# A change to a kernel

A Trainium2 kernel in Tile for eight cores. Each change is traced through the code before it is run; then its result is given, and at the end why.

## The inputs

From the reference program:

~~~python
kernel_name = 'mk_seq_preln_d2_jaxref_r8_c324db'
~~~

The reference program's inputs, by name, type and shape, before any split over the cores:

~~~text
L0_attn_x: bfloat16 [4, 512, 128]
L0_attn_W_in: bfloat16 [128, 128]
L0_attn_b_in: bfloat16 [128]
L0_attn_log_A: bfloat16 [128]
L0_attn_B_vec: bfloat16 [128]
L0_attn_C: bfloat16 [128, 128]
L0_attn_D: bfloat16 [128]
L0_ffn_w_gate: bfloat16 [352, 128]
L0_ffn_w_up: bfloat16 [352, 128]
L0_ffn_w_down: bfloat16 [128, 352]
L1_attn_Wq: bfloat16 [128, 1024]
L1_attn_Wk: bfloat16 [128, 1024]
L1_attn_Wv: bfloat16 [128, 1024]
L1_attn_pre_proj: bfloat16 [16, 16]
L1_attn_post_proj: bfloat16 [16, 16]
L1_attn_mem_k: bfloat16 [16, 16, 64]
L1_attn_mem_v: bfloat16 [16, 16, 64]
L1_attn_Wo: bfloat16 [1024, 128]
L1_attn_bo: bfloat16 [128]
L1_ffn_w12: bfloat16 [8, 256, 128]
L1_ffn_w3: bfloat16 [8, 128, 128]
L1_ffn_shared_w1: bfloat16 [512, 128]
L1_ffn_shared_w2: bfloat16 [512, 128]
L1_ffn_shared_w3: bfloat16 [128, 512]
L1_ffn_router_w: bfloat16 [8, 128]
L1_ffn_expert_bias: bfloat16 [8]
~~~

## The kernel

This version passes the check below.

~~~python
from contextlib import ExitStack
from statistics import NormalDist
import numpy as np
import concourse.bass as bass
import concourse.tile as tile
from concourse import mybir
from concourse.kernels.custom_comms.mesh import (
    tile_mesh_allgather_device,
    tile_mesh_alltoall_device,
)
F32 = mybir.dt.float32
BF = mybir.dt.bfloat16
F16 = mybir.dt.float16
I32 = mybir.dt.int32
ALU = mybir.AluOpType
AF = mybir.ActivationFunctionType
AX = mybir.AxisListType
NEG = -30000.0
GROUPS = [list(range(8))]
EPS = 1e-5
EVALS = 5
VH = {3: 8, 2: 6, 1: 5, 0: 4}
REACH = 200.0
def input_shard_spec():
    return {
        "L0_attn_x": (("core_a", "core_b"), None, None),
        "L1_attn_pre_proj": (None, ("hbm", "core_a", "core_b")),
        "L1_attn_post_proj": (("hbm", "core_a", "core_b"), None),
    }
def _row_table():
    nd = NormalDist()
    t = np.zeros((128, 21), np.float32)
    for r in range(4):
        for p in range(128):
            i = 128 * r + p
            n = i + 1
            if n + 16 <= 64:
                t[p, r], t[p, 4 + r] = -1.0, 1.0
            else:
                z = nd.inv_cdf(min(max(1 - 54.0 / n, 0.03), 0.97))
                t[p, r], t[p, 4 + r] = 0.5 * z, 0.5 * REACH / (n * nd.pdf(z))
    t[:, 8] = [0.0 if p + 17 <= 64 else 1.0 for p in range(128)]
    t[:, 9:18] = np.arange(9)
    return t
def kernel(tc: tile.TileContext, ins: dict, outs: list) -> None:
    nc = tc.nc
    out = outs[0]
    V, S, G, T = nc.vector, nc.scalar, nc.gpsimd, nc.tensor
    with ExitStack() as st:
        cp = st.enter_context(tc.sbuf_pool(name="const", bufs=1))
        pa = st.enter_context(tc.psum_pool(name="pa", bufs=3))
        pst = st.enter_context(tc.psum_pool(name="pst", bufs=3))
        pcc = st.enter_context(tc.psum_pool(name="pcc", bufs=2))
        fst = ExitStack()
        fp = fst.enter_context(tc.sbuf_pool(name="front", bufs=1))
        wk = fst.enter_context(tc.sbuf_pool(name="work", bufs=2))
        def psA(shape, dt=F32):
            return pa.tile(shape, dt, tag="a", name="psa")
        def psS(shape, dt=F32):
            return pst.tile(shape, dt, tag="s", name="pss")
        def psC(shape, dt=F32):
            return pcc.tile(shape, dt, tag="c", name="psc")
        def load(name, shape, src, eng=None, dt=BF, pool=None):
            t = (pool or fp).tile(shape, dt, name=name)
            (eng or nc.sync).dma_start(out=t[:], in_=src)
            return t
        xin = fp.tile([128, 4, 128], BF, name="xin")
        xsrc = ins["L0_attn_x"][0].rearrange("(t p) d -> p t d", p=128)
        nc.sync.dma_start(out=xin[:, 0:2], in_=xsrc[:, 0:2])
        nc.scalar.dma_start(out=xin[:, 2:4], in_=xsrc[:, 2:4])
        wgu_b = fp.tile([128, 6, 128], BF, name="wgu_b")
        wg, wu = ins["L0_ffn_w_gate"], ins["L0_ffn_w_up"]
        nc.scalar.dma_start(out=wgu_b[:, 0:2, :], in_=wg[0:256].rearrange("(c p) d -> p c d", p=128))
        nc.scalar.dma_start(out=wgu_b[0:96, 2, :], in_=wg[256:352])
        win_b = load("win_b", [128, 128], ins["L0_attn_W_in"][:, :])
        vecs = fp.tile([128, 8], BF, name="vecs")
        for i, n in enumerate(["L0_attn_b_in", "L0_attn_B_vec", "L0_attn_log_A"]):
            nc.sync.dma_start(out=vecs[:, i : i + 1], in_=ins[n][:].unsqueeze(1))
        nc.sync.dma_start(out=wgu_b[96:128, 2, :], in_=wu[0:32])
        nc.sync.dma_start(out=wgu_b[:, 3:5, :], in_=wu[32:288].rearrange("(c p) d -> p c d", p=128))
        nc.sync.dma_start(out=wgu_b[0:64, 5, :], in_=wu[288:352])
        c_b = load("c_b", [128, 128], ins["L0_attn_C"][:, :])
        drow = load("drow", [128, 128], ins["L0_attn_D"][:].partition_broadcast(128))
        wd_b = load("wd_b", [128, 352], ins["L0_ffn_w_down"][:, :])
        wk_b = load("wk_b", [128, 1024], ins["L1_attn_Wk"][:, :], nc.scalar)
        wq_b = load("wq_b", [128, 1024], ins["L1_attn_Wq"][:, :])
        preall = load("preall", [128, 16, 2], ins["L1_attn_pre_proj"].rearrange("h k -> (h k)").partition_broadcast(128).rearrange("p (h k) -> p h k", h=16))
        mk_b = load("mk_b", [16, 16, 64], ins["L1_attn_mem_k"].rearrange("h m d -> m h d"))
        postall = load("postall", [128, 2, 16], ins["L1_attn_post_proj"].rearrange("h k -> (h k)").partition_broadcast(128).rearrange("p (h k) -> p h k", h=2))
        wo_b = load("wo_b", [128, 8, 128], ins["L1_attn_Wo"][:, :].rearrange("(c p) d -> p c d", p=128))
        wv_b = load("wv_b", [128, 1024], ins["L1_attn_Wv"][:, :])
        tab_d = nc.inline_tensor(_row_table(), name="row_table")
        tab = cp.tile([128, 21], F32, name="tab")
        nc.sync.dma_start(out=tab[:], in_=tab_d[:, :])
        mv_b = load("mv_b", [16, 16, 64], ins["L1_attn_mem_v"].rearrange("h m d -> m h d"))
        nc.sync.dma_start(out=vecs[:, 3:4], in_=ins["L1_attn_bo"][:].unsqueeze(1))
        ebrow = load("ebrow", [128, 8], ins["L1_ffn_expert_bias"][:].partition_broadcast(128), pool=cp)
        rw_b = load("rw_b", [8, 128], ins["L1_ffn_router_w"][:, :])
        w12_b = load("w12_b", [128, 16, 128], ins["L1_ffn_w12"].rearrange("e (c p) d -> p (e c) d", p=128))
        w3_b = load("w3_b", [128, 8, 128], ins["L1_ffn_w3"].rearrange("e p h -> p e h"))
        sw_b = fp.tile([128, 8, 128], BF, name="sw_b")
        nc.sync.dma_start(out=sw_b[:, 0:4, :], in_=ins["L1_ffn_shared_w1"].rearrange("(c p) d -> p c d", p=128))
        nc.sync.dma_start(out=sw_b[:, 4:8, :], in_=ins["L1_ffn_shared_w2"].rearrange("(c p) d -> p c d", p=128))
        sw3_b = load("sw3_b", [128, 512], ins["L1_ffn_shared_w3"][:, :])
        half = V.partition_id() % 2
        grp = V.partition_id() // 2
        mhalf = cp.tile([128, 40], F32, name="mhalf")
        G.memset(mhalf[:, 0:8], -0.5)
        G.memset(mhalf[:, 8:40], 0.5)
        idf = cp.tile([128, 128], F32, name="idf")
        G.memset(idf[:], 0.0)
        G.affine_select(out=idf[:], in_=idf[:], compare_op=ALU.not_equal, fill=1.0, base=0, pattern=[[-1, 128]], channel_multiplier=1)
        cmask = cp.tile([128, 128], BF, name="cmask")
        G.memset(cmask[:], 0.0)
        G.affine_select(out=cmask[:], in_=cmask[:], compare_op=ALU.is_ge, fill=NEG, base=0, pattern=[[-1, 128]], channel_multiplier=1)
        ones = cp.tile([128, 2], BF, name="ones")
        G.memset(ones[:], 1.0)
        idb = cp.tile([128, 128], BF, name="idb")
        S.copy(out=idb[:], in_=idf[:])
        idh = cp.tile([128, 128], F16, name="idh")
        S.copy(out=idh[:], in_=idf[:])
        win = fp.tile([128, 128], F32, name="win")
        S.copy(out=win[:], in_=win_b[:])
        cmat = fp.tile([128, 128], F32, name="cmat")
        S.copy(out=cmat[:], in_=c_b[:])
        vf = cp.tile([128, 8], F32, name="vf")
        warm = cp.tile([128, 4], F32, name="warm")
        S.activation(out=warm[:, 0:1], in_=mhalf[:, 0:1], func=AF.Silu)
        def layernorm(pool, xs, dst, n):
            stt = pool.tile([128, n, 6], F32, tag="ln_st", name="ln_st")
            mv = pool.tile([128, n, 2], F32, tag="ln_mv", name="ln_mv")
            for i in range(n):
                V.bn_stats(out=stt[:, i, :], in_=xs[i])
                V.bn_aggr(out=mv[:, i, :], in_=stt[:, i, :])
            rs = pool.tile([128, n], F32, tag="ln_rs", name="ln_rs")
            G.tensor_scalar(out=rs[:], in0=mv[:, :, 1], scalar1=EPS, scalar2=None, op0=ALU.add)
            pw = G.tensor_tensor(out=rs[:], in0=rs[:], in1=mhalf[:, 0:n], op=ALU.pow)
            for i in range(n):
                nrm = V.tensor_scalar(out=dst[i], in0=xs[i], scalar1=mv[:, i, 0:1], scalar2=rs[:, i : i + 1], op0=ALU.subtract, op1=ALU.mult)
            return pw, nrm
        def quant(x, q, p, nb, tag, bufs=1, last=None):
            n = nb * 16
            am = wk.tile([128, nb], F32, tag=tag + "am", name="q_am")[0:p]
            sc = wk.tile([128, nb], F32, tag=tag + "sc", name="q_sc")[0:p]
            rs = wk.tile([128, nb], F32, tag=tag + "rs", name="q_rs")[0:p]
            v = wk.tile([128, n], F32, tag=tag + "v", name="q_v", bufs=bufs)[0:p]
            e = wk.tile([128, n], F32, tag=tag + "e", name="q_e", bufs=bufs)[0:p]
            x3 = x.rearrange("p (b j) -> p b j", j=16)
            V.tensor_reduce(out=am, in_=x3, axis=AX.X, op=ALU.max, apply_absolute_value=True)
            V.tensor_scalar(out=sc, in0=am, scalar1=1.0 / 6.0, scalar2=1e-12, op0=ALU.mult, op1=ALU.max)
            V.reciprocal(out=rs, in_=sc)
            V.tensor_scalar(out=rs, in0=rs, scalar1=1.0 - 2.0**-22, scalar2=None, op0=ALU.mult)
            b3 = lambda a: a.unsqueeze(2).to_broadcast([p, nb, 16])
            r3 = lambda a: a.rearrange("p (b j) -> p b j", j=16)
            V.tensor_tensor(out=r3(v), in0=x3, in1=b3(rs), op=ALU.mult)
            V.tensor_scalar(out=e.bitcast(I32), in0=v.bitcast(I32), scalar1=0x7F800000, scalar2=None, op0=ALU.bitwise_and)
            V.tensor_scalar(out=e, in0=e, scalar1=1.0, scalar2=1.5 * 2.0**22, op0=ALU.max, op1=ALU.mult)
            V.tensor_tensor(out=v, in0=v, in1=e, op=ALU.add)
            V.tensor_tensor(out=v, in0=v, in1=e, op=ALU.subtract)
            return (last or V).tensor_tensor(out=r3(q), in0=r3(v), in1=b3(sc), op=ALU.mult)
        def transp4(src, dst, eng, n=4):
            ps = psA([128, 128 * n])
            for t in range(n):
                T.transpose(ps[:, 128 * t : 128 * t + 128], src[:, t, :], idf[:])
            eng(out=dst, in_=ps[:])
        xn = fp.tile([128, 4, 128], F32, name="xn", tag="n")
        ln1, xn_done = layernorm(wk, [xin[:, t, :] for t in range(4)], [xn[:, t, :] for t in range(4)], 4)
        xres = cp.tile([128, 512], F32, name="xres")
        pay2 = fp.tile([128, 384], F32, name="pay2")
        with tc.issue_after(ln1.ins):
            G.memset(vf[:, 7:8], float(np.e))
            G.tensor_copy(out=vf[:, 0:3], in_=vecs[:, 0:3])
            G.tensor_tensor(out=vf[:, 4:5], in0=vf[:, 7:8], in1=vf[:, 2:3], op=ALU.pow)
            G.tensor_scalar(out=vf[:, 5:6], in0=vf[:, 4:5], scalar1=-1.0, scalar2=None, op0=ALU.mult)
            G.memset(xres[:], 0.0)
            G.memset(pay2[:, 256:384], 0.0)
        xnT = fp.tile([128, 512], F32, name="xnT", tag="nT")
        transp4(xn, xnT[:], S.copy)
        ps = psA([128, 512])
        T.matmul(ps[:], lhsT=win[:], rhs=xnT[:], start=True, stop=True)
        bT = fp.tile([128, 512], F32, name="bT")
        V.tensor_scalar(out=bT[:], in0=ps[:], scalar1=vf[:, 0:1], scalar2=vf[:, 1:2], op0=ALU.add, op1=ALU.mult)
        hT = fp.tile([128, 512], F32, name="hT")
        V.tensor_tensor_scan(out=hT[:], data0=vf[:, 5:6].to_broadcast([128, 512]), data1=bT[:], initial=0.0, op0=ALU.mult, op1=ALU.add)
        xd = fp.tile([128, 4, 128], F32, name="xd")
        G.tensor_tensor(out=xd[:], in0=xn[:], in1=drow[:].unsqueeze(1).to_broadcast([128, 4, 128]), op=ALU.mult)
        G.tensor_tensor(out=xd[:], in0=xd[:], in1=xin[:], op=ALU.add)
        hTh = fp.tile([128, 256], F32, name="hTh")
        V.tensor_copy(out=hTh[:], in_=hT[:, bass.ds(half * 256, 256)])
        x1 = fp.tile([128, 2, 128], F32, name="x1")
        ps = psA([128, 2, 128])
        for t in range(2):
            T.matmul(ps[:, t, :], lhsT=hTh[:, 128 * t : 128 * t + 128], rhs=cmat[:], start=True, stop=True)
        V.tensor_tensor(out=x1[:], in0=ps[:], in1=xd[:, bass.ds(half * 2, 2), :], op=ALU.add)
        n1 = fp.tile([128, 2, 128], F32, name="n1")
        ln2, _ = layernorm(wk, [x1[:, t, :] for t in range(2)], [n1[:, t, :] for t in range(2)], 2)
        G.memset(wgu_b[64:128, 5, :], 0.0)
        wgu_q = fp.tile([128, 6, 128], F32, name="wgu_q")
        with tc.issue_after(xn_done.ins):
            for h in range(2):
                sl = slice(3 * h, 3 * h + 3)
                quant(wgu_b[:, sl].rearrange("p a b -> p (a b)"), wgu_q[:, sl].rearrange("p a b -> p (a b)"), 128, 24, "wg", last=G)
        wguT = fp.tile([128, 704], F32, name="wguT")
        for h in range(2):
            ps = psS([128, 384])
            for j in range(3):
                T.transpose(ps[:, 128 * j : 128 * j + 128], wgu_q[:, 3 * h + j, :], idf[:])
            w = 384 if h == 0 else 320
            S.copy(out=wguT[:, 384 * h : 384 * h + w], in_=ps[:, 0:w])
        preb = fp.tile([128, 8, 2], F32, name="preb")
        postb = fp.tile([128, 8, 2], F32, name="postb")
        with tc.issue_after(ln1.ins):
            for s in range(2):
                sl = slice(64 * s, 64 * s + 64)
                G.tensor_copy(out=preb[sl], in_=preall[sl, :, :].rearrange("p (c s) k -> p s c k", s=2)[:, s])
                G.tensor_copy(out=postb[sl], in_=postall[sl, :, :].rearrange("p h (c s) -> p s c h", s=2)[:, s])
        def transp_b(dst, srcs, width, eng):
            for h in (0, 4):
                ps = psS([128, 4, width], BF)
                for c, a in enumerate(srcs[h : h + 4]):
                    T.transpose(ps[:, c, :], a, idb[0 : a.shape[0], 0 : a.shape[0]])
                eng(out=dst[:, h : h + 4], in_=ps[:])
        def scaled(name, src, w, prj, n):
            d = fp.tile([128, 8, 2, w], F32, name=name)
            for c in range(0, 8, n):
                sc = G.tensor_tensor(out=d[:, c : c + n], in0=src[:, c : c + n, :].unsqueeze(2).to_broadcast([128, n, 2, w]), in1=prj[:, c : c + n, :].unsqueeze(3).to_broadcast([128, n, 2, w]), op=ALU.mult)
            return d, sc
        def gather(name, src, w):
            every = fp.tile([128, 8, w], F32, name=name + "all")
            tile_mesh_allgather_device(tc, every[:], src[:], "R p f -> S p R f", replica_groups=GROUPS)
            return every[:].rearrange("p (g s) f -> p s g f", s=2)[:, bass.ds(half, 1)]
        wkT = fp.tile([128, 8, 128], BF, name="wkT")
        transp_b(wkT, [wk_b[:, 128 * c : 128 * c + 128] for c in range(8)], 128, S.copy)
        wqT = fp.tile([128, 8, 128], F32, name="wqT")
        transp_b(wqT, [wq_b[:, 128 * c : 128 * c + 128] for c in range(8)], 128, lambda out, in_: S.mul(out=out, in_=in_, mul=0.125))
        mkT = fp.tile([128, 8, 16], BF, name="mkT")
        mkf = mk_b[:].rearrange("m h d -> m (h d)")
        transp_b(mkT, [mkf[:, 128 * c : 128 * c + 128] for c in range(8)], 16, S.copy)
        wks, _ = scaled("wks", wkT, 128, preb, 2)
        mks, mks_done = scaled("mks", mkT, 16, preb, 8)
        xq = fp.tile([128, 2, 128], F32, name="xq")
        xqT = fp.tile([128, 256], F32, name="xqT")
        xq_done = quant(n1[:].rearrange("p a b -> p (a b)"), xq[:].rearrange("p a b -> p (a b)"), 128, 16, "xq")
        transp4(xq, xqT[:], S.copy, n=2)
        wd_q = fp.tile([128, 352], F32, name="wd_q")
        with tc.issue_after(xq_done.ins):
            quant(wd_b[:], wd_q[:], 128, 22, "wd")
        wdT = fp.tile([128, 3, 128], F32, name="wdT")
        ps = psS([128, 3, 128])
        for j, w in enumerate((128, 128, 96)):
            T.transpose(ps[0:w, j, :], wd_q[:, 128 * j : 128 * j + w], idf[:])
        S.copy(out=wdT[:, 0:2, :], in_=ps[:, 0:2, :])
        S.copy(out=wdT[0:96, 2, :], in_=ps[0:96, 2, :])
        x2 = fp.tile([128, 2, 128], F32, name="x2")
        hqs = []
        for t in range(2):
            pg = psA([128, 352])
            T.matmul(pg[:], lhsT=xqT[:, 128 * t : 128 * t + 128], rhs=wguT[:, 0:352], start=True, stop=True)
            pu = psA([128, 352])
            pu_done = T.matmul(pu[:], lhsT=xqT[:, 128 * t : 128 * t + 128], rhs=wguT[:, 352:704], start=True, stop=True)
            sl = wk.tile([128, 352], F32, tag="th", name="th")
            hh = wk.tile([128, 352], F32, tag="hh", name="hh")
            hq = wk.tile([128, 352], F32, tag="hq", name="hq")
            S.activation(out=sl[:], in_=pg[:], func=AF.Silu)
            V.tensor_tensor(out=hh[:], in0=sl[:], in1=pu[:], op=ALU.mult)
            quant(hh[:], hq[:], 128, 22, "hq", bufs=2)
            hqs.append(hq)
        S.activation(out=warm[:, 1:2], in_=sl[:, 0:1], func=AF.Exp, scale=0.0)
        with tc.issue_after(pu_done.ins):
            pay = fp.tile([128, 288], F32, name="pay")
            ps = psC([128, 256])
            for c in range(8):
                T.matmul(ps[:], lhsT=wqT[:, c, :], rhs=wks[:, c], start=(c == 0), stop=(c == 7))
            S.copy(out=pay[:, 0:256], in_=ps[:])
            ps = psC([128, 32])
            for c in range(8):
                T.matmul(ps[:], lhsT=wqT[:, c, :], rhs=mks[:, c], start=(c == 0), stop=(c == 7))
            S.copy(out=pay[:, 256:288], in_=ps[:])
            mp4 = cp.tile([128, 4, 288], F32, name="mp4")
            V.tensor_copy(out=mp4[:].unsqueeze(1), in_=gather("pay", pay, 288))
        for t in range(2):
            hq = hqs[t]
            ps = psA([128, 3, 128])
            for j, w in enumerate((128, 128, 96)):
                T.transpose(ps[0:w, j, :], hq[:, 128 * j : 128 * j + w], idf[:])
            hqT = wk.tile([128, 3, 128], F32, tag="hqT", name="hqT")
            S.copy(out=hqT[:, 0:2, :], in_=ps[:, 0:2, :])
            hq_done = S.copy(out=hqT[0:96, 2, :], in_=ps[0:96, 2, :])
            pd = psA([128, 128])
            for j, w in enumerate((128, 128, 96)):
                T.matmul(pd[:], lhsT=hqT[0:w, j, :], rhs=wdT[0:w, j, :], start=(j == 0), stop=(j == 2))
            V.tensor_tensor(out=x2[:, t, :], in0=pd[:], in1=x1[:, t, :], op=ALU.add)
        n2 = fp.tile([128, 2, 128], F32, name="n2")
        ln3, _ = layernorm(wk, [x2[:, t, :] for t in range(2)], [n2[:, t, :] for t in range(2)], 2)
        n2L = fp.tile([128, 256], F32, name="n2L")
        transp4(n2, n2L[:], S.copy, n=2)
        n2all = fp.tile([128, 8, 256], F32, name="n2all")
        tile_mesh_allgather_device(tc, n2all[:], n2L[:], "R p f -> S p R f", replica_groups=GROUPS)
        n2T = cp.tile([128, 512], F32, name="n2T")
        V.tensor_copy(out=n2T[:].rearrange("p (s f) -> p s f", s=2), in_=n2all[:, bass.ds(grp * 2, 2), :])
        G.tensor_copy(out=vf[:, 3:4], in_=vecs[:, 3:4])
        ps = psA([128, 256])
        for t in range(2):
            T.transpose(ps[:, 128 * t : 128 * t + 128], x2[:, t, :], idf[:])
        V.tensor_scalar(out=xres[:, bass.ds(half * 256, 256)], in0=ps[:], scalar1=vf[:, 3:4], scalar2=None, op0=ALU.add)
        with tc.issue_after(hq_done.ins):
            wvT = fp.tile([128, 8, 128], F32, name="wvT")
            transp_b(wvT, [wv_b[:, 128 * c : 128 * c + 128] for c in range(8)], 128, S.copy)
            mvT = fp.tile([128, 8, 16], BF, name="mvT")
            mvf = mv_b[:].rearrange("m h d -> m (h d)")
            transp_b(mvT, [mvf[:, 128 * c : 128 * c + 128] for c in range(8)], 16, S.copy)
            wof = fp.tile([128, 8, 128], F32, name="wof")
            S.copy(out=wof[:], in_=wo_b[:])
            with tc.issue_after(mks_done.ins):
                wos, _ = scaled("wos", wo_b, 128, postb, 2)
                mvs, _ = scaled("mvs", mvT, 16, postb, 8)
            ps = psC([128, 256])
            for c in range(8):
                T.matmul(ps[:], lhsT=wvT[:, c, :], rhs=wos[:, c], start=(c == 0), stop=(c == 7))
            S.copy(out=pay2[:, 0:256], in_=ps[:])
            ps = psC([32, 128])
            for c in range(8):
                T.matmul(ps[:], lhsT=mvs[:, c], rhs=wof[:, c, :], start=(c == 0), stop=(c == 7))
            S.copy(out=pay2[0:32, 256:384], in_=ps[:])
            nr4 = cp.tile([128, 4, 384], F32, name="nr4")
            V.tensor_copy(out=nr4[:].unsqueeze(1), in_=gather("pay2", pay2, 384))
            def transp_w(name, srcs):
                n = len(srcs)
                d = cp.tile([128, n, 128], BF, name=name)
                for i in range(0, n, 4):
                    m = min(4, n - i)
                    ps = psS([128, m, 128], BF)
                    for j in range(m):
                        T.transpose(ps[:, j, :], srcs[i + j], idb[:])
                    S.copy(out=d[:, i : i + m, :], in_=ps[:])
                return d
            w12T = transp_w("w12T", [w12_b[:, i, :] for i in range(16)])
            w3T = transp_w("w3T", [w3_b[:, i, :] for i in range(8)])
            swT = transp_w("swT", [sw_b[:, i, :] for i in range(8)])
            sw3T = transp_w("sw3T", [sw3_b[:, 128 * i : 128 * i + 128] for i in range(4)])
            rwT = cp.tile([128, 8], F32, name="rwT")
            ps = psS([128, 8], BF)
            T.transpose(ps[:], rw_b[:], idb[0:8, 0:8])
            S.copy(out=rwT[:], in_=ps[:])
        fst.close()
        ast = ExitStack()
        ap = ast.enter_context(tc.sbuf_pool(name="attn", bufs=1, reuse_waits="tile"))
        aw = ast.enter_context(tc.sbuf_pool(name="attnw", bufs=2, reuse_waits="tile"))
        qT = ap.tile([128, 8, 512], F32, name="qT")
        qn = pa.tile([128, 4, 8], F32, tag="a", name="qn")
        for k in range(8):
            ps = psS([128, 512])
            T.matmul(ps[:], lhsT=mp4[:, k // 2, 128 * (k % 2) : 128 * (k % 2) + 128], rhs=n2T[:], start=True, stop=True)
            V.tensor_copy(out=qT[:, k, :], in_=ps[:])
            sq = aw.tile([128, 512], BF, tag="sq", name="sq")
            S.activation(out=sq[:], in_=ps[:], func=AF.Square)
            for r in range(4):
                T.matmul(qn[:, r, k : k + 1], lhsT=sq[:, 128 * r : 128 * r + 128], rhs=ones[:, 0:1], start=True, stop=True)
        q2 = ap.tile([128, 4, 8], F32, name="q2")
        V.tensor_copy(out=q2[:], in_=qn[:])
        sg = ap.tile([128, 4, 8], F32, name="sg")
        V.tensor_scalar(out=sg[:].bitcast(I32), in0=q2[:].bitcast(I32), scalar1=1, scalar2=None, op0=ALU.logical_shift_right)
        V.tensor_scalar(out=sg[:].bitcast(I32), in0=sg[:].bitcast(I32), scalar1=0x1FBD1DF5, scalar2=None, op0=ALU.add)
        rg = ap.tile([128, 4, 8], F32, name="rg")
        V.reciprocal(out=rg[:], in_=sg[:])
        V.tensor_tensor(out=rg[:], in0=rg[:], in1=q2[:], op=ALU.mult)
        V.tensor_tensor(out=sg[:], in0=sg[:], in1=rg[:], op=ALU.add)
        part = ap.tile([128, 512], F32, name="part")
        flags = ap.tile([128, 4, 8], F32, name="flags")
        cn = psC([128, 4, 8, 16])
        yps = psC([128, 4, 128])
        E, D, TH, MSK, ST = {}, {}, {}, {}, {}
        def build(r):
            W = 128 * (r + 1)
            WT = W + 16
            x = ap.tile([128, 2, 8], F32, name=f"x{r}")
            lo = ap.tile([128, 2, 8], F32, name=f"lo{r}")
            hi = ap.tile([128, 2, 8], F32, name=f"hi{r}")
            ST[r] = x, lo, hi
            reach = ap.tile([128, 8], F32, name=f"rc{r}")
            G.tensor_scalar(out=x[:, 0], in0=sg[:, r, :], scalar1=tab[:, r : r + 1], scalar2=None, op0=ALU.mult)
            G.tensor_scalar(out=reach[:], in0=sg[:, r, :], scalar1=tab[:, 4 + r : 5 + r], scalar2=None, op0=ALU.mult)
            G.tensor_tensor(out=lo[:, 0], in0=x[:, 0], in1=reach[:], op=ALU.subtract)
            G.tensor_tensor(out=hi[:, 0], in0=x[:, 0], in1=reach[:], op=ALU.add)
            G.memset(lo[:, 1], 60.0 + REACH)
            G.memset(hi[:, 1], 60.0 - REACH)
            e = E[r] = ap.tile([128, 8, WT], F32, name=f"e{r}")
            d = D[r] = ap.tile([128, 8, WT], F16, name=f"d{r}")
            MSK[r] = ap.tile([128, 8, WT], F16, name=f"msk{r}")
            nm = ap.tile([128, 8], F32, name=f"nm{r}")
            nw = ap.tile([128, 8], F32, name=f"nw{r}")
            pm = psA([128, 8, 16])
            T.matmul(pm[:], lhsT=n2T[:, 128 * r : 128 * r + 128], rhs=mp4[:, :, 256:288].rearrange("p g f -> p g f"), start=True, stop=True)
            V.tensor_reduce(out=nm[:], in_=pm[:], axis=AX.X, op=ALU.max, negate=True)
            S.copy(out=d[:, :, 0:16], in_=pm[:])
            for k in range(8):
                sp = psS([128, 512])
                T.matmul(sp[:, 0:W], lhsT=qT[:, k, 128 * r : 128 * r + 128], rhs=n2T[:, 0:W], start=True, stop=False)
                T.matmul(sp[:, W - 128 : W], lhsT=idb[:], rhs=cmask[:], start=False, stop=True)
                V.tensor_reduce(out=nw[:, k : k + 1], in_=sp[:, 0:W], axis=AX.X, op=ALU.max, negate=True)
                S.copy(out=d[:, k, 16:WT], in_=sp[:, 0:W])
                V.tensor_tensor(out=nm[:, k : k + 1], in0=nm[:, k : k + 1], in1=nw[:, k : k + 1], op=ALU.min)
                S.activation(out=e[:, k, 16:WT], in_=sp[:, 0:W], func=AF.Exp, bias=nm[:, k : k + 1])
            V.tensor_tensor(out=e[:, :, 0:16], in0=pm[:], in1=nm[:].unsqueeze(2).to_broadcast([128, 8, 16]), op=ALU.add)
            S.activation(out=e[:, :, 0:16], in_=e[:, :, 0:16], func=AF.Exp)
        def evaluate(r, it):
            WT = 128 * (r + 1) + 16
            d = D[r]
            x, lo, hi = ST[r]
            msk = MSK[r]
            last = it == EVALS - 1
            nk = 8 if last else VH[r]
            acc = aw.tile([128, 8], F32, tag=f"acc{r}", name="acc")
            for k in range(nk, 8):
                junk = aw.tile([128, 528], F16, tag="junk", name="junk")
                S.activation(out=junk[:, 0:WT], in_=d[:, k, :], func=AF.Sign, scale=-1.0, bias=x[:, 0, k : k + 1], accum_out=acc[:, k : k + 1])
            for k in range(nk):
                V.tensor_scalar(out=msk[:, k, :], in0=d[:, k, :], scalar1=x[:, 0, k : k + 1], scalar2=None, op0=ALU.is_lt if last else ALU.is_ge)
            n = WT // 16
            for c in range(n):
                T.matmul(cn[:, r, 0:nk], lhsT=idh[:], rhs=msk[:, 0:nk, 16 * c : 16 * c + 16], start=(c == 0), stop=(c == n - 1))
            V.tensor_reduce(out=x[:, 1, 0:nk], in_=cn[:, r, 0:nk], axis=AX.X, op=ALU.add)
            if nk < 8:
                V.tensor_scalar(out=x[:, 1, nk:8], in0=acc[:, nk:8], scalar1=-0.5, scalar2=0.5 * WT, op0=ALU.mult, op1=ALU.add)
            def small(name, dt=F32, w=8):
                return aw.tile([128, w], dt, tag=f"{name}{r}", name=name)
            dv = small("dv")
            G.tensor_scalar(out=dv[:], in0=x[:, 1], scalar1=60.0 - WT if last else -60.0, scalar2=None, op0=ALU.add)
            if not last:
                m1 = small("m1", I32)
                m2 = small("m2", I32)
                m3 = small("m3", I32)
                V.tensor_scalar(out=m1[:], in0=x[:, 1], scalar1=60.0, scalar2=None, op0=ALU.is_gt)
                V.tensor_scalar(out=m2[:], in0=x[:, 1], scalar1=60.0, scalar2=None, op0=ALU.is_le)
                G.tensor_tensor(out=dv[:], in0=dv[:], in1=dv[:], op=ALU.mult)
                G.tensor_scalar(out=m3[:], in0=dv[:], scalar1=20.0, scalar2=None, op0=ALU.is_gt)
                V.copy_predicated(out=lo[:], mask=m1[:].unsqueeze(1).to_broadcast([128, 2, 8]), data=x[:])
                V.copy_predicated(out=hi[:], mask=m2[:].unsqueeze(1).to_broadcast([128, 2, 8]), data=x[:])
                df = aw.tile([128, 2, 8], F32, tag=f"df{r}", name="df")
                V.tensor_tensor(out=df[:], in0=lo[:], in1=hi[:], op=ALU.subtract)
                nt = small("nt")
                V.scalar_tensor_tensor(out=nt[:], in0=lo[:, 1], scalar=-60.0, in1=df[:, 0], op0=ALU.add, op1=ALU.mult)
                V.reciprocal(out=df[:, 1], in_=df[:, 1])
                V.tensor_tensor(out=nt[:], in0=nt[:], in1=df[:, 1], op=ALU.mult)
                V.tensor_tensor(out=nt[:], in0=lo[:, 0], in1=nt[:], op=ALU.subtract)
                V.copy_predicated(out=x[:, 0], mask=m3[:], data=nt[:])
            else:
                G.tensor_tensor(out=flags[:, r], in0=dv[:], in1=dv[:], op=ALU.mult)
                if r == 0:
                    G.tensor_scalar(out=flags[:, 0], in0=flags[:, 0], scalar1=tab[:, 8:9], scalar2=None, op0=ALU.mult)
        ZENG = {r: [G, G, V, G] * 2 for r in range(4)}
        def threshold(r):
            WT = 128 * (r + 1) + 16
            e, d, x = E[r], D[r], ST[r][0]
            z9 = ap.tile([128, 8, 9], F32, name=f"z{r}")
            for k in range(8):
                z = aw.tile([128, 528], F32, tag="z", name="z", bufs=4)
                ZENG[r][k].tensor_tensor(out=z[:, 0:WT], in0=MSK[r][:, k, :], in1=e[:, k, :], op=ALU.mult)
                V.max(out=z9[:, k, 1:9], in_=z[:, 0:WT])
            V.tensor_scalar(out=z9[:, :, 0], in0=z9[:, :, 1], scalar1=1.0 + 2.0**-20, scalar2=None, op0=ALU.mult)
            dd = aw.tile([128, 8], F32, tag="dd", name="dd")
            V.tensor_scalar(out=dd[:], in0=x[:, 1], scalar1=64.0 - WT, scalar2=None, op0=ALU.add)
            oh = aw.tile([128, 8, 9], F32, tag="oh", name="oh")
            V.tensor_tensor(out=oh[:], in0=tab[:, 9:18].unsqueeze(1).to_broadcast([128, 8, 9]), in1=dd[:].unsqueeze(2).to_broadcast([128, 8, 9]), op=ALU.is_equal)
            V.tensor_tensor(out=oh[:], in0=oh[:], in1=z9[:], op=ALU.mult)
            thr = TH[r] = ap.tile([128, 8], F32, name=f"th{r}")
            V.tensor_reduce(out=thr[:], in_=oh[:], axis=AX.X, op=ALU.add)
            if r == 0:
                V.tensor_scalar(out=thr[:], in0=thr[:], scalar1=tab[:, 8:9], scalar2=None, op0=ALU.mult)
        vh = ap.tile([128, 4, 8, 128], F32, name="vh")
        def combine(r):
            W = 128 * (r + 1)
            e, thr = E[r], TH[r]
            sm = aw.tile([128, 8], F32, tag="sm", name="sm")
            for k in range(8):
                V.scalar_tensor_tensor(out=e[:, k, :], in0=e[:, k, :], scalar=thr[:, k : k + 1], in1=e[:, k, :], op0=ALU.is_ge, op1=ALU.mult, accum_out=sm[:, k : k + 1])
            ri = aw.tile([128, 8], F32, tag="ri", name="ri")
            V.reciprocal(out=ri[:], in_=sm[:])
            pmn = aw.tile([128, 8, 16], F32, tag="pmn", name="pmn")
            V.tensor_tensor(out=pmn[:], in0=e[:, :, 0:16], in1=ri[:].unsqueeze(2).to_broadcast([128, 8, 16]), op=ALU.mult)
            tm = psA([32, 4, 128])
            for g in range(4):
                T.transpose(tm[:, g, :], pmn[:, 2 * g : 2 * g + 2, :].rearrange("p a b -> p (a b)"), idf[:])
            am = aw.tile([32, 4, 128], F32, tag="am", name="am")
            S.copy(out=am[:], in_=tm[:])
            yp = yps[:, r]
            for g in range(4):
                T.matmul(yp, lhsT=nr4[0:32, g, 256:384], rhs=am[:, g, :], start=(g == 0), stop=False)
            for k in range(8):
                S.activation(out=e[:, k, 16 : 16 + W], in_=e[:, k, 16 : 16 + W], func=AF.Copy, scale=ri[:, k : k + 1])
                tp = psA([128, 512])
                for j in range(r + 1):
                    T.transpose(tp[:, 128 * j : 128 * j + 128], e[:, k, 16 + 128 * j : 144 + 128 * j], idf[:])
                aT = aw.tile([128, 512], F32, tag="aT", name="aT", bufs=2)
                (S.copy if k % 4 else V.tensor_copy)(out=aT[:, 0:W], in_=tp[:, 0:W])
                for j in range(r + 1):
                    T.matmul(yp, lhsT=vh[:, j, k, :], rhs=aT[:, 128 * j : 128 * j + 128], start=False, stop=(k == 7 and j == r))
            if r == ORDER[-1]:
                S.activation(out=warm[:, 2:3], in_=aT[:, 0:1], func=AF.Silu, scale=0.0)
            V.tensor_tensor(out=part[:, 128 * r : 128 * r + 128], in0=yp, in1=xres[:, 128 * r : 128 * r + 128], op=ALU.add)
        ORDER = (3, 2, 1, 0)
        def values():
            for j in range(4):
                for h0 in (0, 4):
                    ps = psA([128, 4, 128])
                    T.matmul(ps[:], lhsT=n2T[:, 128 * j : 128 * j + 128], rhs=nr4[:, h0 // 2 : h0 // 2 + 2, 0:256], start=True, stop=True)
                    S.copy(out=vh[:, j, h0 : h0 + 4, :], in_=ps[:])
        steps = {3: 0, 2: 1, 1: 2, 0: 2}
        for step in range(EVALS + 9):
            for r in ORDER:
                it = step - steps[r]
                if it == 0:
                    build(r)
                if 0 <= it < EVALS:
                    evaluate(r, it)
                if it == EVALS and r == 3:
                    values()
                if it == EVALS:
                    threshold(r)
                if it == EVALS + 1:
                    combine(r)
        got = cp.tile([128, 8, 64], F32, name="got")
        tile_mesh_alltoall_device(tc, got[:], part[:].rearrange("p (s f) -> p s f", s=8), "R P S F -> S P R F", replica_groups=GROUPS)
        ast.close()
        mp = st.enter_context(tc.sbuf_pool(name="moe", bufs=1, reuse_waits="tile"))
        mw = st.enter_context(tc.sbuf_pool(name="moew", bufs=2, reuse_waits="tile"))
        x3T = mp.tile([128, 4, 64], F32, name="x3T")
        g2 = got[:].rearrange("p (b s) f -> p s b f", s=2)
        V.tensor_tensor(out=x3T[:], in0=g2[:, 0], in1=g2[:, 1], op=ALU.add)
        x3 = mp.tile([128, 2, 128], F32, name="x3")
        ps = psA([128, 2, 128])
        x3Tf = x3T[:].rearrange("p b f -> p (b f)")
        for q in range(2):
            T.transpose(ps[:, q, :], x3Tf[:, 128 * q : 128 * q + 128], idf[:])
        V.tensor_copy(out=x3[:], in_=ps[:])
        n3 = mp.tile([128, 2, 128], F32, name="n3")
        layernorm(mw, [x3[:, t, :] for t in range(2)], [n3[:, t, :] for t in range(2)], 2)
        n3T = mp.tile([128, 256], F32, name="n3T")
        ps = psA([128, 256])
        for q in range(2):
            T.transpose(ps[:, 128 * q : 128 * q + 128], n3[:, q, :], idf[:])
        n3b = mp.tile([128, 256], BF, name="n3b")
        V.tensor_copy(out=n3b[:], in_=ps[:])
        S.copy(out=n3T[:], in_=ps[:])
        gates = mp.tile([128, 2, 8], F32, name="gates")
        for q in range(2):
            ps = psC([128, 8])
            T.matmul(ps[:], lhsT=n3T[:, 128 * q : 128 * q + 128], rhs=rwT[:], start=True, stop=True)
            sg = mw.tile([128, 8], F32, tag="sg", name="sg")
            S.activation(out=sg[:], in_=ps[:], func=AF.Tanh, scale=0.5)
            V.tensor_scalar(out=sg[:], in0=sg[:], scalar1=0.5, scalar2=0.5, op0=ALU.mult, op1=ALU.add)
            sbias = mw.tile([128, 8], F32, tag="sbias", name="sbias")
            V.tensor_tensor(out=sbias[:], in0=sg[:], in1=ebrow[:], op=ALU.add)
            t8 = mw.tile([128, 8], F32, tag="t8", name="t8")
            V.max(out=t8[:], in_=sbias[:])
            V.scalar_tensor_tensor(out=gates[:, q, :], in0=sbias[:], scalar=t8[:, 1:2], in1=sg[:], op0=ALU.is_ge, op1=ALU.mult)
        hs = mp.tile([128, 12, 256], BF, name="hs")
        for u in (8, 9, 10, 11, 0, 1, 2, 3, 4, 5, 6, 7):
            wa = w12T[:, 2 * u, :] if u < 8 else swT[:, u - 8, :]
            wb = w12T[:, 2 * u + 1, :] if u < 8 else swT[:, u - 4, :]
            p1 = psA([128, 256])
            T.matmul(p1[:], lhsT=wa, rhs=n3b[:], start=True, stop=True)
            p2 = psS([128, 256])
            T.matmul(p2[:], lhsT=wb, rhs=n3b[:], start=True, stop=True)
            th = mw.tile([128, 256], F32, tag="th2", name="th2", bufs=3)
            S.activation(out=th[:], in_=p1[:], func=AF.Silu)
            V.tensor_tensor(out=hs[:, u, :], in0=th[:], in1=p2[:], op=ALU.mult)
        acc = mp.tile([128, 2, 128], F32, name="acc")
        mine = mp.tile([128, 2, 128], BF, name="mine")
        for q in range(2):
            tk = slice(128 * q, 128 * q + 128)
            ps = psC([128, 128])
            for u in range(4):
                T.matmul(ps[:], lhsT=hs[:, 8 + u, tk], rhs=sw3T[:, u, :], start=(u == 0), stop=(u == 3))
            V.tensor_tensor(out=acc[:, q, :], in0=ps[:], in1=x3[:, q, :], op=ALU.add)
            for e0 in (0, 4):
                pe = psC([128, 4, 128])
                for i in range(4):
                    T.matmul(pe[:, i, :], lhsT=hs[:, e0 + i, tk], rhs=w3T[:, e0 + i, :], start=True, stop=True)
                for i in range(4):
                    last = e0 + i == 7
                    V.scalar_tensor_tensor(out=mine[:, q, :] if last else acc[:, q, :], in0=pe[:, i, :], scalar=gates[:, q, e0 + i : e0 + i + 1], in1=acc[:, q, :], op0=ALU.mult, op1=ALU.add)
        every = mp.tile([128, 8, 256], BF, name="every")
        tile_mesh_allgather_device(tc, every[:], mine[:].rearrange("p q c -> p (q c)"), "R p f -> S p R f", replica_groups=GROUPS)
        ev = every[:].rearrange("p r (q c) -> p q r c", q=2)
        for q in range(2):
            for s in range(2):
                eng = nc.sync if s else nc.scalar
                eng.dma_start(out=out[2 * q + s].rearrange("(r t) c -> t r c", r=8), in_=ev[64 * s : 64 * s + 64, q])
~~~

## The check

Each version is built for the chip and then run in the instruction-level simulator with its race detector on. The run must end, and the outputs must be finite and agree with the reference within bounds. A version can fail by a data race, a semaphore race, a deadlock, NaN or inf, wrong values, a read of memory that it has not written, or a refusal by the build. The simulator fills memory that was never written with NaN and refuses most reads of bytes that still belong to an earlier tile. Tile gives a tile its slot at its first write; tiles of one tag take their slots in the order in which the code first writes them, while other ready work may be reordered; a deadlock over slots is found when the kernel is built.

## Change 1, to the kernel above

~~~diff
--- before.py
+++ after.py
@@ -95,13 +95,13 @@
         mv_b = load("mv_b", [16, 16, 64], ins["L1_attn_mem_v"].rearrange("h m d -> m h d"))
         nc.sync.dma_start(out=vecs[:, 3:4], in_=ins["L1_attn_bo"][:].unsqueeze(1))
         ebrow = load("ebrow", [128, 8], ins["L1_ffn_expert_bias"][:].partition_broadcast(128), pool=cp)
-        rw_b = load("rw_b", [8, 128], ins["L1_ffn_router_w"][:, :])
-        w12_b = load("w12_b", [128, 16, 128], ins["L1_ffn_w12"].rearrange("e (c p) d -> p (e c) d", p=128))
-        w3_b = load("w3_b", [128, 8, 128], ins["L1_ffn_w3"].rearrange("e p h -> p e h"))
-        sw_b = fp.tile([128, 8, 128], BF, name="sw_b")
+        rw_b = load("rw_b", [8, 128], ins["L1_ffn_router_w"][:, :], pool=cp)
+        w12_b = load("w12_b", [128, 16, 128], ins["L1_ffn_w12"].rearrange("e (c p) d -> p (e c) d", p=128), pool=cp)
+        w3_b = load("w3_b", [128, 8, 128], ins["L1_ffn_w3"].rearrange("e p h -> p e h"), pool=cp)
+        sw_b = cp.tile([128, 8, 128], BF, name="sw_b")
         nc.sync.dma_start(out=sw_b[:, 0:4, :], in_=ins["L1_ffn_shared_w1"].rearrange("(c p) d -> p c d", p=128))
         nc.sync.dma_start(out=sw_b[:, 4:8, :], in_=ins["L1_ffn_shared_w2"].rearrange("(c p) d -> p c d", p=128))
-        sw3_b = load("sw3_b", [128, 512], ins["L1_ffn_shared_w3"][:, :])
+        sw3_b = load("sw3_b", [128, 512], ins["L1_ffn_shared_w3"][:, :], pool=cp)
         half = V.partition_id() % 2
         grp = V.partition_id() // 2
         mhalf = cp.tile([128, 40], F32, name="mhalf")
@@ -225,10 +225,10 @@
             for c in range(0, 8, n):
                 sc = G.tensor_tensor(out=d[:, c : c + n], in0=src[:, c : c + n, :].unsqueeze(2).to_broadcast([128, n, 2, w]), in1=prj[:, c : c + n, :].unsqueeze(3).to_broadcast([128, n, 2, w]), op=ALU.mult)
             return d, sc
-        def gather(name, src, w):
-            every = fp.tile([128, 8, w], F32, name=name + "all")
+        def gather(name, src, w, pool=fp, sel=half):
+            every = pool.tile([128, 8, w], F32, name=name + "all")
             tile_mesh_allgather_device(tc, every[:], src[:], "R p f -> S p R f", replica_groups=GROUPS)
-            return every[:].rearrange("p (g s) f -> p s g f", s=2)[:, bass.ds(half, 1)]
+            return every[:].rearrange("p (g s) f -> p s g f", s=2)[:, bass.ds(sel, 1)]
         wkT = fp.tile([128, 8, 128], BF, name="wkT")
         transp_b(wkT, [wk_b[:, 128 * c : 128 * c + 128] for c in range(8)], 128, S.copy)
         wqT = fp.tile([128, 8, 128], F32, name="wqT")
@@ -323,25 +323,8 @@
                 T.matmul(ps[:], lhsT=mvs[:, c], rhs=wof[:, c, :], start=(c == 0), stop=(c == 7))
             S.copy(out=pay2[0:32, 256:384], in_=ps[:])
             nr4 = cp.tile([128, 4, 384], F32, name="nr4")
-            V.tensor_copy(out=nr4[:].unsqueeze(1), in_=gather("pay2", pay2, 384))
-            def transp_w(name, srcs):
-                n = len(srcs)
-                d = cp.tile([128, n, 128], BF, name=name)
-                for i in range(0, n, 4):
-                    m = min(4, n - i)
-                    ps = psS([128, m, 128], BF)
-                    for j in range(m):
-                        T.transpose(ps[:, j, :], srcs[i + j], idb[:])
-                    S.copy(out=d[:, i : i + m, :], in_=ps[:])
-                return d
-            w12T = transp_w("w12T", [w12_b[:, i, :] for i in range(16)])
-            w3T = transp_w("w3T", [w3_b[:, i, :] for i in range(8)])
-            swT = transp_w("swT", [sw_b[:, i, :] for i in range(8)])
-            sw3T = transp_w("sw3T", [sw3_b[:, 128 * i : 128 * i + 128] for i in range(4)])
-            rwT = cp.tile([128, 8], F32, name="rwT")
-            ps = psS([128, 8], BF)
-            T.transpose(ps[:], rw_b[:], idb[0:8, 0:8])
-            S.copy(out=rwT[:], in_=ps[:])
+            nr_src = gather("pay2", pay2, 384, cp, G.partition_id() % 2)
+            G.tensor_copy(out=nr4[:].unsqueeze(1), in_=nr_src)
         fst.close()
         ast = ExitStack()
         ap = ast.enter_context(tc.sbuf_pool(name="attn", bufs=1, reuse_waits="tile"))
@@ -449,55 +432,60 @@
                 if r == 0:
                     G.tensor_scalar(out=flags[:, 0], in0=flags[:, 0], scalar1=tab[:, 8:9], scalar2=None, op0=ALU.mult)
         ZENG = {r: [G, G, V, G] * 2 for r in range(4)}
-        def threshold(r):
+        Z9 = {}
+        def threshold(r, g):
             WT = 128 * (r + 1) + 16
-            e, d, x = E[r], D[r], ST[r][0]
-            z9 = ap.tile([128, 8, 9], F32, name=f"z{r}")
-            for k in range(8):
+            e, x = E[r], ST[r][0]
+            hd = slice(4 * g, 4 * g + 4)
+            z9 = aw.tile([128, 4, 9], F32, tag="z9", name="z9")
+            for k in range(4 * g, 4 * g + 4):
                 z = aw.tile([128, 528], F32, tag="z", name="z", bufs=4)
                 ZENG[r][k].tensor_tensor(out=z[:, 0:WT], in0=MSK[r][:, k, :], in1=e[:, k, :], op=ALU.mult)
-                V.max(out=z9[:, k, 1:9], in_=z[:, 0:WT])
+                V.max(out=z9[:, k - 4 * g, 1:9], in_=z[:, 0:WT])
             V.tensor_scalar(out=z9[:, :, 0], in0=z9[:, :, 1], scalar1=1.0 + 2.0**-20, scalar2=None, op0=ALU.mult)
-            dd = aw.tile([128, 8], F32, tag="dd", name="dd")
-            V.tensor_scalar(out=dd[:], in0=x[:, 1], scalar1=64.0 - WT, scalar2=None, op0=ALU.add)
-            oh = aw.tile([128, 8, 9], F32, tag="oh", name="oh")
-            V.tensor_tensor(out=oh[:], in0=tab[:, 9:18].unsqueeze(1).to_broadcast([128, 8, 9]), in1=dd[:].unsqueeze(2).to_broadcast([128, 8, 9]), op=ALU.is_equal)
+            dd = aw.tile([128, 4], F32, tag="dd", name="dd")
+            V.tensor_scalar(out=dd[:], in0=x[:, 1, hd], scalar1=64.0 - WT, scalar2=None, op0=ALU.add)
+            oh = aw.tile([128, 4, 9], F32, tag="oh", name="oh")
+            V.tensor_tensor(out=oh[:], in0=tab[:, 9:18].unsqueeze(1).to_broadcast([128, 4, 9]), in1=dd[:].unsqueeze(2).to_broadcast([128, 4, 9]), op=ALU.is_equal)
             V.tensor_tensor(out=oh[:], in0=oh[:], in1=z9[:], op=ALU.mult)
-            thr = TH[r] = ap.tile([128, 8], F32, name=f"th{r}")
+            thr = TH[r, g] = ap.tile([128, 4], F32, name=f"th{r}_{g}")
             V.tensor_reduce(out=thr[:], in_=oh[:], axis=AX.X, op=ALU.add)
             if r == 0:
                 V.tensor_scalar(out=thr[:], in0=thr[:], scalar1=tab[:, 8:9], scalar2=None, op0=ALU.mult)
         vh = ap.tile([128, 4, 8, 128], F32, name="vh")
-        def combine(r):
+        def combine(r, g):
             W = 128 * (r + 1)
-            e, thr = E[r], TH[r]
-            sm = aw.tile([128, 8], F32, tag="sm", name="sm")
-            for k in range(8):
-                V.scalar_tensor_tensor(out=e[:, k, :], in0=e[:, k, :], scalar=thr[:, k : k + 1], in1=e[:, k, :], op0=ALU.is_ge, op1=ALU.mult, accum_out=sm[:, k : k + 1])
-            ri = aw.tile([128, 8], F32, tag="ri", name="ri")
-            V.reciprocal(out=ri[:], in_=sm[:])
-            pmn = aw.tile([128, 8, 16], F32, tag="pmn", name="pmn")
-            V.tensor_tensor(out=pmn[:], in0=e[:, :, 0:16], in1=ri[:].unsqueeze(2).to_broadcast([128, 8, 16]), op=ALU.mult)
-            tm = psA([32, 4, 128])
-            for g in range(4):
-                T.transpose(tm[:, g, :], pmn[:, 2 * g : 2 * g + 2, :].rearrange("p a b -> p (a b)"), idf[:])
-            am = aw.tile([32, 4, 128], F32, tag="am", name="am")
-            S.copy(out=am[:], in_=tm[:])
+            e, thr = E[r], TH[r, g]
+            hd = slice(4 * g, 4 * g + 4)
             yp = yps[:, r]
-            for g in range(4):
-                T.matmul(yp, lhsT=nr4[0:32, g, 256:384], rhs=am[:, g, :], start=(g == 0), stop=False)
-            for k in range(8):
-                S.activation(out=e[:, k, 16 : 16 + W], in_=e[:, k, 16 : 16 + W], func=AF.Copy, scale=ri[:, k : k + 1])
+            sm = aw.tile([128, 4], F32, tag="sm", name="sm")
+            ri = aw.tile([128, 4], F32, tag="ri", name="ri")
+            for h in range(4):
+                k = 4 * g + h
+                V.scalar_tensor_tensor(out=e[:, k, :], in0=e[:, k, :], scalar=thr[:, h : h + 1], in1=e[:, k, :], op0=ALU.is_ge, op1=ALU.mult, accum_out=sm[:, h : h + 1])
+                if h % 2:
+                    V.reciprocal(out=ri[:, h - 1 : h + 1], in_=sm[:, h - 1 : h + 1])
+            for h in range(4):
+                k = 4 * g + h
+                S.activation(out=e[:, k, :], in_=e[:, k, :], func=AF.Copy, scale=ri[:, h : h + 1])
                 tp = psA([128, 512])
                 for j in range(r + 1):
                     T.transpose(tp[:, 128 * j : 128 * j + 128], e[:, k, 16 + 128 * j : 144 + 128 * j], idf[:])
-                aT = aw.tile([128, 512], F32, tag="aT", name="aT", bufs=2)
+                aT = aw.tile([128, 512], F32, tag="aT", name="aT", bufs=3)
                 (S.copy if k % 4 else V.tensor_copy)(out=aT[:, 0:W], in_=tp[:, 0:W])
                 for j in range(r + 1):
-                    T.matmul(yp, lhsT=vh[:, j, k, :], rhs=aT[:, 128 * j : 128 * j + 128], start=False, stop=(k == 7 and j == r))
-            if r == ORDER[-1]:
-                S.activation(out=warm[:, 2:3], in_=aT[:, 0:1], func=AF.Silu, scale=0.0)
-            V.tensor_tensor(out=part[:, 128 * r : 128 * r + 128], in0=yp, in1=xres[:, 128 * r : 128 * r + 128], op=ALU.add)
+                    T.matmul(yp, lhsT=vh[:, j, k, :], rhs=aT[:, 128 * j : 128 * j + 128], start=(k == 0 and j == 0), stop=False)
+            tm = psA([32, 2, 128])
+            for i in range(2):
+                T.transpose(tm[:, i, :], e[:, 4 * g + 2 * i : 4 * g + 2 * i + 2, 0:16], idf[:])
+            am = aw.tile([32, 2, 128], F32, tag="am", name="am")
+            S.copy(out=am[:], in_=tm[:])
+            for i in range(2):
+                T.matmul(yp, lhsT=nr4[0:32, 2 * g + i, 256:384], rhs=am[:, i, :], start=False, stop=(g == 1 and i == 1))
+            if g == 1:
+                if r == ORDER[-1]:
+                    S.activation(out=warm[:, 2:3], in_=aT[:, 0:1], func=AF.Silu, scale=0.0)
+                V.tensor_tensor(out=part[:, 128 * r : 128 * r + 128], in0=yp, in1=xres[:, 128 * r : 128 * r + 128], op=ALU.add)
         ORDER = (3, 2, 1, 0)
         def values():
             for j in range(4):
@@ -505,6 +493,23 @@
                     ps = psA([128, 4, 128])
                     T.matmul(ps[:], lhsT=n2T[:, 128 * j : 128 * j + 128], rhs=nr4[:, h0 // 2 : h0 // 2 + 2, 0:256], start=True, stop=True)
                     S.copy(out=vh[:, j, h0 : h0 + 4, :], in_=ps[:])
+        w12T = cp.tile([128, 16, 128], BF, name="w12T")
+        w3T = cp.tile([128, 8, 128], BF, name="w3T")
+        swT = cp.tile([128, 8, 128], BF, name="swT")
+        sw3T = cp.tile([128, 4, 128], BF, name="sw3T")
+        rwT = cp.tile([128, 8], F32, name="rwT")
+        def ffn_weights():
+            srcs = [(w12T, i, w12_b[:, i, :]) for i in range(16)] + [(w3T, i, w3_b[:, i, :]) for i in range(8)]
+            srcs += [(swT, i, sw_b[:, i, :]) for i in range(8)] + [(sw3T, i, sw3_b[:, 128 * i : 128 * i + 128]) for i in range(4)]
+            for i in range(0, 36, 4):
+                ps = psA([128, 4, 128], BF)
+                for j in range(4):
+                    T.transpose(ps[:, j, :], srcs[i + j][2], idb[:])
+                d, c, _ = srcs[i]
+                S.copy(out=d[:, c : c + 4, :], in_=ps[:])
+            ps = psA([128, 8], BF)
+            T.transpose(ps[:], rw_b[:], idb[0:8, 0:8])
+            S.copy(out=rwT[:], in_=ps[:])
         steps = {3: 0, 2: 1, 1: 2, 0: 2}
         for step in range(EVALS + 9):
             for r in ORDER:
@@ -516,9 +521,12 @@
                 if it == EVALS and r == 3:
                     values()
                 if it == EVALS:
-                    threshold(r)
-                if it == EVALS + 1:
-                    combine(r)
+                    threshold(r, 0)
+                    combine(r, 0)
+                    threshold(r, 1)
+                    combine(r, 1)
+                if it == EVALS and r == 3:
+                    ffn_weights()
         got = cp.tile([128, 8, 64], F32, name="got")
         tile_mesh_alltoall_device(tc, got[:], part[:].rearrange("p (s f) -> p s f", s=8), "R P S F -> S P R F", replica_groups=GROUPS)
         ast.close()
~~~

### Trace

1. Hunks in order.
 - Loads: `rw_b`, `w12_b`, `w3_b`, `sw_b` and `sw3_b` move from `front` to `const`.
 - `gather` takes `pool=fp, sel=half`.
 - The second gather puts `pay2all` in `cp`, with a selector from `G.partition_id() % 2`. The copy into `nr4` moves from Vector to GpSimd. `transp_w` and its calls go.
 - `threshold(r, g)` handles four heads. `z9` becomes an `aw` tag of shape [128,4,9]; `dd`, `oh` and `thr` shrink to four heads.
 - `combine(r, g)` handles four heads, drops `pmn`, scales all of `e[:, k, :]`, does the memory part last, and gives `aT` three buffers.
 - `ffn_weights()` does the weight transposes through tag "a" of PSUM.
 - The step loop runs threshold and combine twice at `it == EVALS`, then `ffn_weights` for r = 3.

2. Does the attention phase still fit?
 - Moved weights: 256 + 4096 + 2048 + 2048 + 1024 = 9472 bytes per partition. `pay2all` is 8·384·4 = 12288.
 - The other `const` tiles come to about 27.7 KB (`w12T` 4096, `nr4` 6144, `mp4` 4608, and so on), so `const` is near 49.5 KB.
 - `attn`: e, d and msk take 8·(4+2+2)·(144+272+400+528) = 86016; `qT` and `vh` take 16384 each; the rest is near 3.8 KB. The sum is about 122.6 KB.
 - `attnw`: z 8448, aT 6144, am 2048, junk 2112, sq 2048 and small tags, about 23.5 KB.
 - The total is about 195.6 KB. The Trainium skill gives about 208 KiB usable, 212992 bytes, so roughly 17 KB is left. In the front phase these bytes only change pools. Scratch inside the mesh helpers is not printed.

3. Who writes the moved weights before their first read? The same `load` calls and two `sw_b` DMAs do, under the same names. Because they now live in `const`, `fst.close()` does not release them before `ffn_weights` reads them. The late read is covered.

4. The gather. `pay2all` lies in a pool that lives to the end, so no later tile takes its bytes while a peer writes. `pay2` stays in `front` and is read by the allgather as before. The view is [128,1,4,384], selected by `bass.ds(sel, 1)`, matching `nr4[:].unsqueeze(1)`. The reader is GpSimd and the register comes from `G`, so the engine owns its register. Both operands are SBUF and F32, so GpSimd's lack of a PSUM port does not matter.

5. Can a GpSimd wait on the gather form a cycle? GpSimd's inputs to `pay2` are `wos`, `mvs` and the memset of `pay2[:, 256:384]`; all are written ahead of the copy and none needs `nr4`. The later GpSimd work in `build` only waits longer. The helper's send code is not printed, but in source order it precedes the copy, and each core runs the same program. No printed edge leads back.

6. `threshold`, g = 0: `hd` = 0:4, k = 0..3, `z9[:, k, 1:9]`. For g = 1: k = 4..7, `z9[:, 0..3, 1:9]`. Column 0 is written from column 1 before `oh` multiplies by `z9`, so all 36 elements are defined. `x[:, 1, hd]` is [128,4]. The count from the last evaluation covers all eight heads since `nk = 8 if last`. `TH[r, g]` has a separate name for each half.

7. `combine(r, 0)` changes `e[:, 0:4]` in place, after which `threshold(r, 1)` reads `e[:, 4:8]`. Could the second half read masked values? The ranges are disjoint and `MSK` is untouched. `sm[:, 0:2]` is complete at h = 1, where `ri[:, 0:2]` is written; h = 3 writes `ri[:, 2:4]`. Every scale column therefore has a writer before the ACTIVATE.

8. Memory columns. `e[:, k, :]` now scales columns 0..15 too, which equals the old `pmn`. For g = 0, i = 1 the transpose takes heads 2 and 3 and the matmul uses `nr4[0:32, 1, 256:384]`; for g = 1, i = 1, heads 6 and 7 and index 3. The old pairing of index g with heads 2g and 2g+1 is kept.

9. Is the transpose input legal? `e[:, a:a+2, 0:16]` is [128,2,16] with head step WT, passed without a rearrange. The partition is dim 0 and later dims step inside the row, inside the tensor, as the skill requires. 2·16 = 32 output partitions match `tm[:, i, :]`, [32,128]. A stationary operand with two free dims already occurs as `lhsT=mvs[:, c]`, though that one is contiguous and goes through `matmul`. Whether `T.transpose` itself checks for two dims is not printed; this stays a residual risk.

10. PSUM accumulation in `yps`, one bank for four r. The first matmul is now k = 0, j = 0 with `start=True`, over all 128 columns of `yps[:, r]`; every other has start False, and the last is g = 1, i = 1. The PSUM page says `first_mm` clears bits over the whole bank, so could r = 2's start destroy r = 3's partial sum? Source order completes both halves of r = 3 at step 5, r = 2 at step 6, then r = 1 and r = 0 at step 7, each whole. Same-bank TensorE instructions within one tensor keep queue order, and the read into `part` follows the stop. Cleared bits of a finished group leave its data in place. Nothing interleaves.

11. Tag "a" has three slots. At step 5: eight `values` tiles, then tp ×4, tm, tp ×4, tm, then ten for `ffn_weights`. All `build` calls end by step 2, and `qn` was read into `q2`. Each tile is drained by a copy that comes before the third-following allocation, so code order is a valid order. `cn` and `yps` hold the two "c" slots as before. `z` (4), `aT` (3), `am` (2) and `z9` (2) also have readers that come before their reuse. No slot cycle appears.

12. `ffn_weights`: i = 0..12 fill `w12T` at 0, 4, 8, 12; i = 16, 20 fill `w3T` at 0, 4; i = 24, 28 fill `swT`; i = 32 fills `sw3T` at 0. No group of four straddles two destinations. Each PSUM tile is [128,4,128] BF, 1 KiB, within a bank, and the transposes write bf16 from bf16. `rwT` is filled last. All are read only after the alltoall.

13. `vh` is written by `values()` before `combine(3, 0)`, and `values` reads `nr4` after the GpSimd copy. `warm[:, 2:3]` reads the last `aT` of r = 0, g = 1, column 0, which was written. `part` gets all four column blocks before the alltoall.

14. Weighing: no ordering, value or space fault follows from the printed lines. The riskiest new access is the strided three-dim transpose input; its shape closes against `tm[:, i, :]`, and a hidden builder check would make it a refusal. Next is the one-bank accumulation, closed by `start=(k == 0 and j == 0)` and queue order. The forecast is that the version passes.

Verdict before the run: it passes the check (chance of passing: 80 in 100).

### Result

The version was refused by the build.

~~~text
AssertionError: matmul: the stationary operand (lhsT) lowers to [[4224, 128], [528, 2], [1, 16]], which must be a [K, M] pattern with exactly one free dimension (got 3 dims including the partition dim); slice or rearrange lhsT so its free dims merge (the compiler back end: "RHS AP can only have one free dimension")
~~~

## Trying a fix

Step 9 names this operand. In `[[4224, 128], [528, 2], [1, 16]]`, 4224 is 8·528 for `e3`, and head step 528 exceeds run 16, so the free dims cannot merge. The repair packs the scaled columns contiguously before `T.transpose`; a small tile leaves `e` and its scaling intact.

~~~diff
--- before.py
+++ after.py
@@ -476,7 +476,9 @@
                 for j in range(r + 1):
                     T.matmul(yp, lhsT=vh[:, j, k, :], rhs=aT[:, 128 * j : 128 * j + 128], start=(k == 0 and j == 0), stop=False)
+            pmn = aw.tile([128, 4, 16], F32, tag="pmn", name="pmn")
+            V.tensor_copy(out=pmn[:], in_=e[:, hd, 0:16])
             tm = psA([32, 2, 128])
             for i in range(2):
-                T.transpose(tm[:, i, :], e[:, 4 * g + 2 * i : 4 * g + 2 * i + 2, 0:16], idf[:])
+                T.transpose(tm[:, i, :], pmn[:, 2 * i : 2 * i + 2, :].rearrange("p a b -> p (a b)"), idf[:])
             am = aw.tile([32, 2, 128], F32, tag="am", name="am")
             S.copy(out=am[:], in_=tm[:])
~~~

The stationary operand becomes 32 adjacent columns of `pmn`, one free dimension, with the same heads and order. The copy follows all four scaling ACTIVATEs of its half. Two `pmn` buffers cost 512 bytes per partition against the roughly 17 KB left in step 2, and each is read before its reuse. The refusal may have hidden a slot or space fault, since nothing after it was built; the trace gives no printed line for one. Chance of passing: 86 in 100.

The patched version passed the check.

The run confirms that the compact `pmn` operand builds and that the check finds no second fault behind the refusal; the patched version was not run on a chip. The patch cures the fault for the check. It gives up the direct read of `e` by `T.transpose` and adds one Vector copy per half, while the ScalarE scaling stays. The copy could also sit on GpSimd, since both operands are in SBUF; no run tested that.

## Why change 1 failed

The deciding rule comes from the message: outside the `DoubleRow` perf modes, the stationary operand of a matmul, which a transpose's data is too, must be a `[K, M]` pattern with exactly one free dimension once adjacent dims have merged.

What protected these lines before the change was the compact tile `pmn`. It held the 16 memory columns of each head at a head step of 16, so `pmn[:, 2 * g : 2 * g + 2, :].rearrange("p a b -> p (a b)")` was one dim of 32. The change dropped it.

On a chip. The build refuses this version, so no program exists and nothing reaches a chip.

The trace in hindsight. Step 9 reached the exact operand and its head step WT, then wrote that "a stationary operand with two free dims already occurs as `lhsT=mvs[:, c]`". That precedent does not hold: `mvs` is `[128, 8, 2, 16]`, so `mvs[:, c]` has steps 16 and 1 with counts 2 and 16, which merge into one dim of 32. The step noticed the contiguity and the different call, but left the matter as "a residual risk" without asking whether the new operand merges. Its partition rule answered a different question.

Step 8 said the scaled columns equal "the old `pmn`". The values match, and the patched version keeps that scaling, but the compact layout was lost. Step 14 ranked the operand as the riskiest and said its shape closes against `tm[:, i, :]`; 2·16 = 32 matches the output but says nothing of the free dims. The possible refusal it named is what came, and the forecast of a pass set it aside.

To carry over. When a change feeds a matmul or transpose straight from a wider tile in place of a compact copy, work out the step and count of each free dim of the stationary operand, and check that they merge into one.
